# Shifting the next batch's key projection one slot later in the PE, ACT and DVE attention pipelines, with the matching prologue rearranged

A Trainium2 kernel in raw Bass, reviewed for correctness before it was run.

## The reference

~~~python
import numpy as np
import jax
import jax.numpy as jnp
def _softmax(x, axis=-1):
    return jax.nn.softmax(x, axis=axis)
def _gelu(x):
    return jax.nn.gelu(x, approximate=True)
def _silu(x):
    return jax.nn.silu(x)
def _sigmoid(x):
    return jax.nn.sigmoid(x)
def _layernorm(x, axis=-1, eps=1e-05):
    m = jnp.mean(x, axis=axis, keepdims=True)
    v = jnp.var(x, axis=axis, keepdims=True)
    return (x - m) / jnp.sqrt(v + eps)
def _scatter_add(tgt, idx, src, axis=0):
    return tgt.at[idx].add(src)
def _segment_sum(src, seg, n):
    return jax.ops.segment_sum(src, seg, n)
kernel_name = 'mk_flamingo_gated_d1_seqx_r4_484079'
def setup_inputs(seed: int=0):
    np.random.seed(seed)
    _w = jnp.asarray
    def _rec_inputs():
        import jax
        import jax.numpy as jnp
        _rk = jax.random.key(seed)
        x = -0.0002928 + 1 * jax.random.normal(jax.random.fold_in(_rk, 1), (16, 112, 256), jnp.float32)
        _lenS = 112 - jax.random.randint(jax.random.fold_in(_rk, 7), (16,), 0, max(1, 112 // 4) + 1, jnp.int32)
        _lenS2 = 375 - jax.random.randint(jax.random.fold_in(_rk, 8), (16,), 0, max(1, 375 // 4) + 1, jnp.int32)
        _ctx_1024P = jax.random.normal(jax.random.fold_in(_rk, 11), (16, 16, 256), jnp.float32)
        _ctx_1024c = jax.random.dirichlet(jax.random.fold_in(_rk, 511), 0.3 * jnp.ones((16,), jnp.float32), (16, 375))
        _ctx_1024t = jnp.einsum('bsk,bkd->bsd', _ctx_1024c, _ctx_1024P)
        _ctx_1024t = _ctx_1024t * jax.lax.rsqrt(jnp.mean(jnp.square(_ctx_1024t)) + 1e-12) * 0.953939
        ctx_1024 = -1.39393e-06 + 0.999914 * (_ctx_1024t + 0.3 * jax.random.normal(jax.random.fold_in(_rk, 611), (16, 375, 256), jnp.float32))
        fside_BxSxS2_0 = jax.random.uniform(jax.random.fold_in(_rk, 12), (16, 112, 375), jnp.float32, 0.0, 1)
        _validS = jnp.arange(112)[None, :] < _lenS[:, None]
        _validS2 = jnp.arange(375)[None, :] < _lenS2[:, None]
        _causal = jnp.tril(jnp.ones((112, 112), dtype=bool))
        mask_BxSxS2_ik1 = jnp.where(jnp.broadcast_to(_validS2[:, None, :], (16, 112, 375)), 1, 0).astype(jnp.int32)
        _g = jax.random.normal(jax.random.fold_in(_rk, 9001), (2, 1), jnp.float32)
        _g = jnp.sign(_g) * jnp.maximum(jnp.abs(_g), 1.0) + (_g == 0) * 1.0
        g_xattn = _g[0]
        g_ffn = _g[1]
        return (x, ctx_1024, fside_BxSxS2_0, mask_BxSxS2_ik1, g_xattn, g_ffn)
    x, ctx_1024, fside_BxSxS2_0, mask_BxSxS2_ik1, g_xattn, g_ffn = _rec_inputs()
    def _L0_xattn_setup():
        import jax, jax.numpy as jnp
        import numpy as np
        NUM_HEADS = 16
        HIDDEN = 256
        B, S = (2, 512)
        def _split_heads(x, H):
            b, s, d = x.shape
            return x.reshape(b, s, H, d // H).transpose(0, 2, 1, 3)
        key = jax.random.key(seed)
        ks = jax.random.split(key, 14)
        D = HIDDEN
        scale = 1.0 / np.sqrt(D)
        inp = {'query': jax.random.normal(ks[0], (B, S, D), jnp.float32), 'key_in': jax.random.normal(ks[1], (B, S, D), jnp.float32), 'value': jax.random.normal(ks[2], (B, S, D), jnp.float32), 'group_prob': jax.random.uniform(ks[3], (B, S, S), jnp.float32), 'mask': jax.random.randint(ks[4], (B, S, S), 0, 2, jnp.int32), 'wq_k': jax.random.normal(ks[5], (D, D), jnp.float32) * scale, 'wq_b': jnp.zeros((D,), jnp.float32), 'wk_k': jax.random.normal(ks[6], (D, D), jnp.float32) * scale, 'wk_b': jnp.zeros((D,), jnp.float32), 'wv_k': jax.random.normal(ks[7], (D, D), jnp.float32) * scale, 'wv_b': jnp.zeros((D,), jnp.float32), 'wo_k': jax.random.normal(ks[8], (D, D), jnp.float32) * scale, 'wo_b': jnp.zeros((D,), jnp.float32)}
        return inp
    _L0_xattn_all = _L0_xattn_setup()
    _L0_xattn_in = {k: v for k, v in _L0_xattn_all.items() if k in ('wq_k', 'wq_b', 'wk_k', 'wk_b', 'wv_k', 'wv_b', 'wo_k', 'wo_b')}
    del _L0_xattn_all
    def _L0_ffn_setup():
        import jax, jax.numpy as jnp
        import numpy as np
        D, H, O, E, TOPK = (256, 1024, 256, 8, 2)
        B, S = (4, 256)
        key = jax.random.key(seed)
        ks = jax.random.split(key, 12)
        std = 0.02
        return {'hidden_states': jax.random.normal(ks[0], (B, S, D), dtype=jnp.float32), 'norm_weight': jnp.ones((D,), dtype=jnp.float32), 'router_w': jax.random.normal(ks[1], (E, D), dtype=jnp.float32) * std, 'sw1': jax.random.normal(ks[2], (D, H), dtype=jnp.float32) * (1.0 / np.sqrt(D)), 'sb1': jnp.zeros((H,), dtype=jnp.float32), 'sw2': jax.random.normal(ks[3], (H, O), dtype=jnp.float32) * (1.0 / np.sqrt(H)), 'sb2': jnp.zeros((O,), dtype=jnp.float32), 'ew1': jax.random.normal(ks[4], (E, D, H), dtype=jnp.float32) * (1.0 / np.sqrt(D)), 'eb1': jnp.zeros((E, H), dtype=jnp.float32), 'ew2': jax.random.normal(ks[5], (E, H, O), dtype=jnp.float32) * (1.0 / np.sqrt(H)), 'eb2': jnp.zeros((E, O), dtype=jnp.float32)}
    _L0_ffn_all = _L0_ffn_setup()
    _L0_ffn_in = {k: v for k, v in _L0_ffn_all.items() if k in ('norm_weight', 'router_w', 'sw1', 'sb1', 'sw2', 'sb2', 'ew1', 'eb1', 'ew2', 'eb2')}
    del _L0_ffn_all
    return {'x': x, 'ctx_1024': ctx_1024, 'fside_BxSxS2_0': fside_BxSxS2_0, 'mask_BxSxS2_ik1': mask_BxSxS2_ik1, 'g_xattn': g_xattn, 'g_ffn': g_ffn, 'L0_xattn_wq_k': _L0_xattn_in['wq_k'], 'L0_xattn_wq_b': _L0_xattn_in['wq_b'], 'L0_xattn_wk_k': _L0_xattn_in['wk_k'], 'L0_xattn_wk_b': _L0_xattn_in['wk_b'], 'L0_xattn_wv_k': _L0_xattn_in['wv_k'], 'L0_xattn_wv_b': _L0_xattn_in['wv_b'], 'L0_xattn_wo_k': _L0_xattn_in['wo_k'], 'L0_xattn_wo_b': _L0_xattn_in['wo_b'], 'L0_ffn_norm_weight': _L0_ffn_in['norm_weight'], 'L0_ffn_router_w': _L0_ffn_in['router_w'], 'L0_ffn_sw1': _L0_ffn_in['sw1'], 'L0_ffn_sb1': _L0_ffn_in['sb1'], 'L0_ffn_sw2': _L0_ffn_in['sw2'], 'L0_ffn_sb2': _L0_ffn_in['sb2'], 'L0_ffn_ew1': _L0_ffn_in['ew1'], 'L0_ffn_eb1': _L0_ffn_in['eb1'], 'L0_ffn_ew2': _L0_ffn_in['ew2'], 'L0_ffn_eb2': _L0_ffn_in['eb2']}
def reference(x, ctx_1024, fside_BxSxS2_0, mask_BxSxS2_ik1, g_xattn, g_ffn, L0_xattn_wq_k, L0_xattn_wq_b, L0_xattn_wk_k, L0_xattn_wk_b, L0_xattn_wv_k, L0_xattn_wv_b, L0_xattn_wo_k, L0_xattn_wo_b, L0_ffn_norm_weight, L0_ffn_router_w, L0_ffn_sw1, L0_ffn_sb1, L0_ffn_sw2, L0_ffn_sb2, L0_ffn_ew1, L0_ffn_eb1, L0_ffn_ew2, L0_ffn_eb2):
    import jax
    import jax.numpy as jnp
    def _L0_xattn_ref(query, key_in, value, group_prob, mask, wq_k, wq_b, wk_k, wk_b, wv_k, wv_b, wo_k, wo_b):
        import jax, jax.numpy as jnp
        import numpy as np
        NUM_HEADS = 16
        HIDDEN = 256
        B, S = (2, 512)
        def _split_heads(x, H):
            b, s, d = x.shape
            return x.reshape(b, s, H, d // H).transpose(0, 2, 1, 3)
        H = NUM_HEADS
        dh = query.shape[-1] // H
        q = _split_heads(query @ wq_k + wq_b, H)
        k = _split_heads(key_in @ wk_k + wk_b, H)
        v = _split_heads(value @ wv_k + wv_b, H)
        logits = jnp.einsum('bhqd,bhkd->bhqk', q, k) / jnp.sqrt(jnp.asarray(dh, q.dtype))
        neg = (1.0 - mask.astype(q.dtype)) * -1000000000.0
        logits = logits + neg[:, None, :, :]
        attn = jax.nn.softmax(logits, axis=-1)
        attn = attn * group_prob[:, None, :, :]
        out = jnp.einsum('bhqk,bhkd->bhqd', attn, v)
        out = out.transpose(0, 2, 1, 3).reshape(query.shape[0], -1, H * dh)
        return out @ wo_k + wo_b
    def _L0_ffn_ref(hidden_states, norm_weight, router_w, sw1, sb1, sw2, sb2, ew1, eb1, ew2, eb2):
        import jax, jax.numpy as jnp
        import numpy as np
        D, H, O, E, TOPK = (256, 1024, 256, 8, 2)
        B, S = (4, 256)
        b, s, d = hidden_states.shape
        var = jnp.mean(jnp.square(hidden_states), axis=-1, keepdims=True)
        normed = hidden_states * jax.lax.rsqrt(var + 1e-08) * norm_weight
        shared = jnp.maximum(normed @ sw1 + sb1, 0.0) @ sw2 + sb2
        flat = normed.reshape(-1, d)
        T = flat.shape[0]
        probs = jax.nn.sigmoid(flat @ router_w.T)
        scores, idx = jax.lax.top_k(probs, TOPK)
        w = scores / (jnp.sum(scores, axis=-1, keepdims=True) + 1e-06)
        comb = jnp.zeros((T, E), dtype=flat.dtype)
        comb = comb.at[jnp.arange(T)[:, None], idx].add(w)
        h = jnp.maximum(jnp.einsum('td,edh->teh', flat, ew1) + eb1[None, :, :], 0.0)
        eo = jnp.einsum('teh,eho->teo', h, ew2) + eb2[None, :, :]
        routed = jnp.einsum('teo,te->to', eo, comb)
        return shared + routed.reshape(b, s, -1)
    x = x + jnp.tanh(g_xattn[0]) * _L0_xattn_ref(_layernorm(x, axis=-1), ctx_1024, ctx_1024, fside_BxSxS2_0, mask_BxSxS2_ik1, L0_xattn_wq_k, L0_xattn_wq_b, L0_xattn_wk_k, L0_xattn_wk_b, L0_xattn_wv_k, L0_xattn_wv_b, L0_xattn_wo_k, L0_xattn_wo_b)
    x = x + jnp.tanh(g_ffn[0]) * _L0_ffn_ref(_layernorm(x, axis=-1), L0_ffn_norm_weight, L0_ffn_router_w, L0_ffn_sw1, L0_ffn_sb1, L0_ffn_sw2, L0_ffn_sb2, L0_ffn_ew1, L0_ffn_eb1, L0_ffn_ew2, L0_ffn_eb2)
    return x
_drawn_inputs = setup_inputs
def setup_inputs(seed=0):
    import zlib
    import numpy as np
    out = dict(_drawn_inputs(seed))
    spreads = {'L0_xattn_wq_b': (0.0, 0.1),
     'L0_xattn_wk_b': (0.0, 0.1),
     'L0_xattn_wv_b': (0.0, 0.1),
     'L0_xattn_wo_b': (0.0, 0.1),
     'L0_ffn_norm_weight': (1.0, 0.2),
     'L0_ffn_sb1': (0.0, 0.1),
     'L0_ffn_sb2': (0.0, 0.1),
     'L0_ffn_eb1': (0.0, 0.1),
     'L0_ffn_eb2': (0.0, 0.1)}
    factors = {}
    for name, (base, spread) in spreads.items():
        noise = np.random.default_rng([zlib.crc32(name.encode()), seed]).standard_normal(out[name].shape)
        drawn = base * np.exp(spread * noise) if base else spread * noise
        out[name] = jnp.asarray(drawn.astype(out[name].dtype))
    for name, factor in factors.items():
        out[name] = (out[name] * factor).astype(out[name].dtype)
    return out
~~~

## The kernel before

This version passed the check below.

Parts that the change does not touch are left out, as marked.

~~~python
from contextlib import ExitStack
import concourse.bass as bass
from concourse import mybir
F32, F16, I32 = mybir.dt.float32, mybir.dt.float16, mybir.dt.int32
ALU = mybir.AluOpType
ACT = mybir.ActivationFunctionType
AX = mybir.AxisListType
P = 128
B, S, D = 16, 112, 256
S2, H = 375, 16
DH = D // H
T = B * S
NT = T // P
NTP = 8
KC = 3
KP = S2 // KC
ND = D // P
E, F = 8, 1024
NF = F // P
TILE = 256
ST = T // TILE
RT = (2 * T + E * (TILE - 1)) // TILE
ZT = -(-(RT + 2) // (B - 2))
ROWS = ZT * (B - 2) * TILE
assert ROWS >= (RT + 2) * TILE
RW = 2 * D + 4
YPAD = 4
YROWS = YPAD + 2 * T
SMALLS = 9
PROBS = 8
PREP = 4
BIAS_TILES = 2
LEAD = 3
ZEROS = B - 2
QB = 4
QC = B // QB
Q_TILES = [range(-(-c * QB * S // P), -(-(c + 1) * QB * S // P)) for c in range(QC)]
W_ORDER = (1, 0, 2, 3)
HI, LO = 0, 1
PASSES = ((HI, HI), (HI, LO), (LO, HI))
ORDER = [h + d for h in range(0, H, 4) for d in (0, 2, 1, 3)]
SLOT = 64
STACK = 3 * DH
Q_PARTS, K_PARTS = (HI, LO, HI), (HI, HI, LO)
BACK = 2
LN_EPS, RMS_EPS = 1e-5, 1e-8
BIG = 3.0e38
def flamingo_block(nc, x, ctx, gp, mask, g_xattn, g_ffn, wq, bq, wk, bk, wv, bv, wo, bo, nw, router,
# ... lines 49 to 51 left out
    k_scratch = nc.dram_tensor("k_scratch", (B, H, STACK, S2), F16, kind="Internal").ap()
    q_scratch = nc.dram_tensor("q_scratch", (H, STACK, T), F16, kind="Internal").ap()
    x_sent = nc.dram_tensor("x_sent", (ROWS, RW), F16, kind="Internal").ap()
    y_back = nc.dram_tensor("y_back", (YROWS, D), F32, kind="Internal").ap()
    with ExitStack() as st:
        def sb(name, shape, dt):
            return st.enter_context(nc.sbuf_tensor(name, shape, dt))
        def sem(name):
            return st.enter_context(nc.semaphore(name))
# ... lines 61 to 134 left out
        PAD = 2 * DH
# ... lines 136 to 138 left out
        NX = 2 * ND * F // 2 // D
        y_sb = sb("y_sb", [P, TILE // P, D], F32)
        zero = y_sb[:, :, :].rearrange("p a d -> p (a d)").bitcast(F16)
        ps = st.enter_context(nc.psum_tensor("ps", [P, 8, 512], F32))
        SC, PT, OB, PR = (0, 1), (2, 3), (4, 5), (6, 7)
# ... lines 144 to 185 left out
        SC_FREE, PROBS_FREE, PT_FREE, AT_FREE, O_FREE, Y_FREE = 2, PROBS, 2, 2, 2, 1
        def bank(n, rows, cols):
            return ps[0:rows, n, 0:cols]
        POOL_HEADS = (0, 4, 8, 12)
        NPOOL, NDVE = len(POOL_HEADS), H - len(POOL_HEADS)
# ... lines 191 to 336 left out
        def _(pool):
# ... lines 338 to 397 left out
            def step(t, p, own, ahead, more=True, last=False):
                for k, n in enumerate(POOL_HEADS):
# ... lines 400 to 412 left out
                    if not more:
                        first = (k + (len(POOL_HEADS) if last else 0)) * BIAS_TILES
                        if first < NT:
                            tiles = slice(first, min(first + BIAS_TILES, NT))
                            pool.tensor_tensor(x_sb[:, tiles], x_sb[:, tiles],
                                               bo_bc[:, :].unsqueeze(1).to_broadcast([P, tiles.stop - first, D]), ALU.add).then_inc(resid, 1)
                    if k in (2, 3) and not last:
                        take_queries(t + 1, 1 - p, k - 2)
# ... lines 421 to 451 left out
            for e in range(E):
                first = pool.value_load(tile_of[0:1, e:e + 1], min_val=e, max_val=RT)
                end = pool.value_load(tile_of[0:1, e + 1:e + 2], min_val=e + 1, max_val=RT)
                if e + 1 < E:
                    split_low(e + 2, e % 2)
                with pool.Fori(first, end) as r:
                    made, gone = pool.compute_val(2 * r + 2 * ST + 4), pool.compute_val(32 * r + 32)
                    pool.wait_ge(consts, 4)
# ... lines 460 to 467 left out
        def _(act):
# ... lines 469 to 480 left out
                                   bias=bcol[:, m:m + 1]).then_inc(q_hi, 1)
            def prep_piece(b, k, p):
                act.wait_ge(prep_mm, 7 * b + k + 1)
                if k < 2:
                    act.activation(ctxT[:, :, k].rearrange("p a (c n) -> p a c n", c=KC), turned_ctx(k)[:, :, :, 0:KP],
                                   ACT.Copy).then_inc(prep_act, 1)
                elif k < 4:
                    if not (isinstance(b, int) and b == 0):
                        act.wait_ge(k_out, 96 * b)
                    act.activation(kT[:, HI, k - 2], bank(PR[k - 2], P, S2), ACT.Identity,
                                   bias=bcol[:, k:k + 1]).then_inc(prep_act, 1)
                elif k == 6:
                    act.activation(gpT[:, p], bank(PR[1], KP, KC * S).rearrange("p (c q) -> p c q", c=KC), ACT.Copy).then_inc(prep_act, 1)
                elif k == 4:
                    if isinstance(b, int) and b == 0:
                        act.wait_ge(pad_zero, 2)
                    act.activation(head_columns(p, 0, 2), bank(PR[1], KP, 2 * D).rearrange("p (c h d) -> p c h d", c=2, h=H),
                                   ACT.Copy).then_inc(prep_act, 1)
                else:
                    act.activation(head_columns(p, 2, 3), bank(PR[0], KP, D).rearrange("p (c h d) -> p c h d", c=1, h=H),
                                   ACT.Copy).then_inc(prep_act, 1)
            def head_columns(p, first, end):
                return values_pad[p][:, first:end, 0:H * PAD].rearrange("p c (h e) -> p c h e", h=H)[:, :, :, DH:PAD]
            def take_sums(t, p):
                act.wait_ge(rT_mm, t + 1)
                act.wait_ge(o_read, t + O_FREE)
                act.activation(rT[:, :, :], turned_sums(p), ACT.Copy).then_inc(rT_made, 1)
            def split_out(t):
                act.wait_ge(o_read, t + 1 + O_FREE)
                act.activation(oT[:, HI, :, bass.ds(t * S, S)], o32[:, :, :], ACT.Copy).then_inc(oT_hi, 1)
            weights_high(W_ORDER[0])
            act.wait_ge(small_T, 1)
            act.activation(bcol[:, 0:2], bank(PR[0], P, 4)[:, 0:2], ACT.Copy, scale=0.25).then_inc(small_out, 1)
            act.activation(bcol[:, 2:4], bank(PR[0], P, 4)[:, 2:4], ACT.Copy).then_inc(small_out, 1)
            weights_high(W_ORDER[1])
            act.wait_ge(dve_ask, 1)
            act.activation(nrm[:, 1], nrm[:, 0], ACT.Sqrt).then_inc(act_gave, 1)
            for k in range(4):
                prep_piece(0, k, 0)
            turned_high(Q_TILES[0])
            turned_high(Q_TILES[1])
            queries_high(0)
            weights_high(W_ORDER[2])
            weights_high(W_ORDER[3])
            act.wait_ge(in_small, 16 * SMALLS)
            act.activation(bv_pair[:, HI], bv_in[:, :], ACT.Copy).then_inc(w_hi, 1)
            for c in range(1, QC):
                if c + 1 < QC:
                    turned_high(Q_TILES[c + 1])
                queries_high(c)
            for k in range(4, 7):
                prep_piece(0, k, 0)
            act.wait_ge(small_T, 3)
            act.activation(b1[:, :, :], bank(PT[0], P, NF * (E + 1)).rearrange("p (f e) -> p f e", f=NF), ACT.Copy).then_inc(small_out, 1)
            act.activation(routerT[:, HI], bank(PT[1], P, ND * E).rearrange("p (c e) -> p c e", c=ND), ACT.Copy).then_inc(small_out, 1)
            act.activation(gates[:, :], gates[:, :], ACT.Tanh).then_inc(act_gave, 1)
            def copy_probs(t, n):
                act.wait_ge(pt_made, 16 * t + n + 1 + PROBS_FREE)
                act.wait_ge(av_made, 8 * t + n // 2 - 1 + AT_FREE)
                act.activation(probsT[:, n % 4], bank(PT[n % 2], KP, KC * S).rearrange("p (c q) -> p c q", c=KC), ACT.Copy).then_inc(pt_copied, 1)
            pieces = {0: 1, 3: 2, 5: 3, 11: 4, 13: 5, 14: 6}
            def step(t, p, first=False, t_next=True, t_after=True):
                act.wait_ge(rr_made, t + 1)
                for n in range(H):
                    act.wait_ge(sc_read, 16 * t + n + 1 + SC_FREE)
                    act.activation(probs[:, n % PROBS], probs[:, n % PROBS], ACT.Exp, bias=negmax[:, p, n:n + 1], scale=-1.0,
                                   accum_out=rowsum[:, p, ORDER[n]:ORDER[n] + 1]).then_inc(exp_made, 1)
                    if n - LEAD + 1 in POOL_HEADS:
                        copy_probs(t, n - LEAD + 1)
                    if t_next and n in pieces:
                        prep_piece(t + 1, pieces[n], 1 - p)
                    if t_after and n == H - 1:
                        prep_piece(t + 2, 0, p)
                    if n == 6 and not first:
                        take_sums(t - 1, 1 - p)
                    if n == 10 and not first:
                        split_out(t - 1)
            prep_piece(1, 0, 1)
            step(0, 0, first=True)
            with act.Fori(0, B // 2 - 2) as i:
                step(2 * i + 1, 1)
                step(2 * i + 2, 0)
            step(B - 3, 1)
            step(B - 2, 0, t_after=False)
            step(B - 1, 1, t_next=False, t_after=False)
            take_sums(B - 1, 1)
            split_out(B - 1)
            act.wait_ge(in_w1, 16)
            act.activation(w1[:, 0, HI], w1s[:, :, :], ACT.Copy).then_inc(w1_hi, 1)
            act.wait_ge(in_w2, 16)
            act.activation(w2[:, 0, HI], w2s[:, :, :], ACT.Copy).then_inc(w2_hi, 1)
            act.wait_ge(dve_ask, 2)
            act.activation(nrm[:, 1], nrm[:, 0], ACT.Sqrt).then_inc(act_gave, 1)
            def turned(i):
                act.wait_ge(n2_T, i + 1)
                act.activation(x2T[:, :, :, i * P:(i + 1) * P].rearrange("p a c t -> p (a c) t"),
                               ps[:, i % 4, 0:D].bitcast(F16).rearrange("p (c t) -> p c t", t=P), ACT.Copy).then_inc(n2_Ts, 1)
            act.wait_ge(root_made, 1)
            for i in range(NT):
                act.wait_ge(n2_made, i + 1)
                act.activation(xpair[:, i, 0:D], xn2[:, i], ACT.Copy, scale=nrm[:, 2, i:i + 1]).then_inc(n2_hi, 1)
                if i >= 2:
                    turned(i - 2)
            turned(NT - 2)
            turned(NT - 1)
            def split_high(n, p):
                act.wait_ge(in_w1, 16 * n + 16)
                act.activation(w1[:, p, HI], w1s[:, :, :], ACT.Copy).then_inc(w1_hi, 1)
            def activate(i, e):
                for f in range(NF):
                    act.wait_ge(h_mm, NF * i + (f | 1) + 1)
                    act.activation(hid32[:, f], ps[:, f // 2 % 4, f % 2 * TILE:(f % 2 + 1) * TILE], ACT.Relu,
                                   bias=b1[:, f, e:e + 1]).then_inc(h_relu, 1)
            def take_tile(r):
                act.wait_ge(xT_mm, r + 1)
                act.activation(xT[:, :, :], ps[:, 6, 0:2 * TILE].bitcast(F16).rearrange("p (c t) -> p c t", c=2 * ND),
                               ACT.Copy).then_inc(xT_made, 1)
            def load_tile(r):
                act.dma_start(xin[:, :, :], x_sent[bass.ds(r * TILE, TILE)].rearrange("(a p) c -> p a c", p=P)).then_inc(x_in, 16)
            activate(0, E)
            split_high(1, 1)
# ... lines 602 to 609 left out
            for e in range(E):
                first = act.value_load(tile_of[0:1, e:e + 1], min_val=e, max_val=RT)
                end = act.value_load(tile_of[0:1, e + 1:e + 2], min_val=e + 1, max_val=RT)
                if e + 1 < E:
                    split_high(e + 2, e % 2)
                with act.Fori(first, end) as r:
                    activate(r + ST, e)
                    take_tile(r + 1)
# ... lines 618 to 625 left out
        def _(pe):
# ... lines 627 to 635 left out
                        mm = pe.transpose(ps[:, i % 4, c * P:(c + 1) * P], xn[:, i % NX, c * P:(c + 1) * P], ident[:, :])
                    mm.then_inc(xn_T, 1)
            def queries(c):
                pe.wait_ge(w_lo, 2)
                pe.wait_ge(xn_hi, Q_TILES[c].stop)
                pe.wait_ge(xn_lo, Q_TILES[c].stop)
                for m in range(ND):
                    if c > 0:
                        pe.wait_ge(q_lo, ND * (c - 1) + m + 1)
                    parts = [(w, a, k) for k in range(ND) for w, a in PASSES]
                    for j, (w, a, k) in enumerate(parts):
                        mm = pe.matmul(bank(OB[m], P, QB * S), wpair[:, 0, w, k, m * P:(m + 1) * P],
                                       xnT[:, a, k, c * QB * S:(c + 1) * QB * S], start=(j == 0), stop=(j == len(parts) - 1))
                    mm.then_inc(q_mm, 1)
            def turn_ctx(b, k):
                if k == 0:
                    pe.wait_ge(ctx_lo, b + 1)
                    if isinstance(b, int) and b == 0:
                        pe.wait_ge(small_out, 2)
                    else:
                        pe.wait_ge(prep_act, 7 * b - 1)
                elif not (isinstance(b, int) and b == 0):
                    pe.wait_ge(prep_act, 7 * b)
                for a in range(2):
                    for c in range(KC):
                        mm = pe.transpose(turned_ctx(k)[:, a, c, 0:KP], ctx_pair[:, a, c, k * P:(k + 1) * P], ident16[0:KP, 0:KP])
                mm.then_inc(prep_mm, 1)
            def keys(b, m, part):
                if part == 0:
                    pe.wait_ge(prep_act, 7 * b + 2)
                    if isinstance(b, int) and b == 0 and m == 0:
                        pe.wait_ge(w_lo, 1)
                for j, (w, a) in enumerate(PASSES):
                    mm = pe.matmul(bank(PR[m], P, S2), wpair[:, 1, w, part, m * P:(m + 1) * P], ctxT[:, a, part],
                                   start=(part == 0 and j == 0), stop=(part == 1 and j == 2))
                if part == 1:
                    mm.then_inc(prep_mm, 1)
            def turn_gp(b, p, n):
                pe.wait_ge(in_gp[p], 16 * n)
                pe.wait_ge(prep_act, 7 * b + 5)
                for c in range(KC):
                    mm = pe.transpose(ps[0:KP, PR[1], c * S:(c + 1) * S], gp_in[:, p, c * KP:(c + 1) * KP], ident[0:S, 0:S])
                mm.then_inc(prep_mm, 1)
            def vals(b, c, part):
                if c == 0 and part == 0:
                    pe.wait_ge(prep_lo, 2 * b + 2)
                    if isinstance(b, int) and b == 0:
                        pe.wait_ge(w_lo, 5)
                        pe.wait_ge(consts, 4)
                to = ps[0:KP, PR[0] if c == 2 else PR[1], c % 2 * D:c % 2 * D + D]
                if part == 0:
                    for a in range(2):
                        pe.matmul(to, ones16[0:1, 0:KP], bv_pair[0:1, a], start=(a == 0), stop=False)
                for j, (a, w) in enumerate(PASSES):
                    mm = pe.matmul(to, ctxT[:, a, part, c * KP:(c + 1) * KP], wpair[:, 2, w, part], start=False, stop=(part == 1 and j == 2))
                if part == 1 and c > 0:
                    mm.then_inc(prep_mm, 1)
            def prep_slot(b, n, p, loads):
                if n < 2:
                    turn_ctx(b, n)
                elif 3 <= n < 7:
                    keys(b, (n - 3) // 2, (n - 3) % 2)
                elif 9 <= n < 15:
                    vals(b, (n - 9) // 2, (n - 9) % 2)
                elif n == 15:
                    turn_gp(b, p, loads)
            def turn_sums(t, p):
                pe.wait_ge(rr_made, t + 1 + O_FREE)
                for c in range(ND):
                    mm = pe.transpose(turned_sums(p)[:, c], rrow[:, c * H // ND:(c + 1) * H // ND].rearrange("q h d -> q (h d)"),
                                      ident[0:S, 0:S])
                mm.then_inc(rT_mm, 1)
            def scores(t, n, p, loaded=None):
                h = ORDER[n]
                if n % (H // ND) == 0:
                    pe.wait_ge(k_in[p][n // (H // ND)], loaded)
                    pe.wait_ge(qb_made, 2 * t + 1 + n // (H // ND))
                pe.wait_ge(sc_read, 16 * t + n + 1)
                rows = slice(h % 2 * SLOT, h % 2 * SLOT + STACK)
                pe.matmul(bank(SC[n % 2], S, S2), qb[rows, p, h // 2], kst[rows, p, h // 2], start=True, stop=True).then_inc(sc_made, 1)
            def turn_probs(t, n):
                if n in POOL_HEADS:
                    pe.wait_ge(gp_times, NPOOL * t + by_pool(n))
                else:
                    pe.wait_ge(exp_made, 16 * t + n + 1)
                if n - 2 in POOL_HEADS:
                    pe.wait_ge(pt_copied, NPOOL * t + by_pool(n - 2))
                else:
                    pe.wait_ge(pt_read, NDVE * t + by_dve(n - 2) + PT_FREE)
                for c in range(KC):
                    mm = pe.transpose(ps[0:KP, PT[n % 2], c * S:(c + 1) * S], probs[:, n % PROBS, c * KP:(c + 1) * KP], ident[0:S, 0:S])
                mm.then_inc(pt_made, 1)
            def values(t, n, p):
                if n == 0:
                    pe.wait_ge(o_read, t + 1)
                    pe.wait_ge(prep_act, 7 * t + 7)
                pe.wait_ge(pt_read, NDVE * t + by_dve(n + 1) + PT_FREE)
                if n in POOL_HEADS or n + 1 in POOL_HEADS:
                    pe.wait_ge(pt_copied, NPOOL * t + by_pool(n + 1))
                for c in range(KC):
                    for k in (n, n + 1):
                        h = ORDER[k]
                        half, row = h // (H // ND), h % (H // ND) // 2 * PAD
                        first = h * PAD + (DH if h % 2 == 0 else 0)
                        mm = pe.matmul(ps[row:row + PAD, OB[p], half * S:(half + 1) * S], values_pad[p][:, c, first:first + PAD],
                                       probsT[:, k % 4, c], start=(h % 2 == 0 and c == 0), stop=(h % 2 == 1 and c == KC - 1))
                mm.then_inc(av_made, 1)
            pe.sem_inc(pt_made, PROBS_FREE)
            pe.sem_inc(av_made, AT_FREE)
            for n in range(7):
                prep_slot(0, n, 0, 1)
            turn_x(Q_TILES[0])
            for c in range(QC):
                if c + 1 < QC:
                    turn_x(Q_TILES[c + 1])
                queries(c)
            for n in range(7, H):
                prep_slot(0, n, 0, 1)
            pe.wait_ge(in_small, 16 * SMALLS)
            pe.wait_ge(xn_lo, NT)
            for f in range(NF):
                mm = pe.transpose(ps[:, PT[0], f * (E + 1):(f + 1) * (E + 1)], b1_in[:, f * P:(f + 1) * P], ident[0:E + 1, 0:E + 1])
            mm.then_inc(small_T, 1)
            for c in range(ND):
                mm = pe.transpose(ps[:, PT[1], c * E:(c + 1) * E], r_in[:, c * P:(c + 1) * P], ident[0:E, 0:E])
            mm.then_inc(small_T, 1)
            for n in range(LEAD + 1):
                scores(0, n, 0, 32)
            for n in range(PREP):
                prep_slot(1, n, 1, 1)
            def step(t, p, loads, loaded, loaded_next, first=False, t_next=True, t_after=True):
                for n in range(H):
                    turn_probs(t, n)
                    ahead = n + LEAD + 1
                    if ahead < H:
                        scores(t, ahead, p, loaded)
                    elif t_next:
                        scores(t + 1, ahead - H, 1 - p, loaded_next)
                    if n % 2 == 0:
                        if n > 0:
                            values(t, n - 2, p)
                        elif not first:
                            values(t - 1, H - 2, 1 - p)
                    if n == 3 and not first:
                        turn_sums(t - 1, 1 - p)
                    if n + PREP < H and t_next:
                        prep_slot(t + 1, n + PREP, 1 - p, loads)
                    if n + PREP >= H and t_after:
                        prep_slot(t + 2, n + PREP - H, p, None)
            pe.wait_ge(small_out, 4)
            pe.wait_ge(w_lo, 6)
            step(0, 0, 1, 32, 32, first=True)
            with pe.Fori(0, B // 2 - 2) as i:
                step(2 * i + 1, 1, i + 2, i * 32 + 32, i * 32 + 64)
                step(2 * i + 2, 0, i + 2, i * 32 + 64, i * 32 + 64)
            step(B - 3, 1, B // 2, 32 * B // 2 - 32, 32 * B // 2)
            step(B - 2, 0, B // 2, 32 * B // 2, 32 * B // 2, t_after=False)
            step(B - 1, 1, None, 32 * B // 2, None, t_next=False, t_after=False)
            values(B - 1, H - 2, 1)
            turn_sums(B - 1, 1)
            pe.wait_ge(oT_hi, B)
            pe.wait_ge(oT_lo, B)
            for i in range(NT):
                if i >= 2:
                    pe.wait_ge(x2_made, i - 1)
                parts = [(a, w, k) for k in range(ND) for a, w in PASSES]
                for j, (a, w, k) in enumerate(parts):
                    mm = pe.matmul(bank(OB[i % 2], P, D), oT[:, a, k, i * P:(i + 1) * P], wpair[:, 3, w, k],
                                   start=(j == 0), stop=(j == len(parts) - 1))
                mm.then_inc(pj_mm, 1)
            def route(i):
                pe.wait_ge(n2_Ts, i + 1)
                parts = [(a, w, k) for k in range(ND) for a in range(2) for w in range(2)]
                for j, (a, w, k) in enumerate(parts):
                    mm = pe.matmul(ps[:, PR[1], P + i * E:P + (i + 1) * E], x2T[:, a, k, i * P:(i + 1) * P], routerT[:, w, k],
                                   start=(j == 0), stop=(j == len(parts) - 1))
                mm.then_inc(rl_mm, 1)
            for i in range(NT):
                pe.wait_ge(n2_hi, i + 1)
                pe.wait_ge(n2_lo, i + 1)
                if i >= 4:
                    pe.wait_ge(n2_Ts, i - 3)
                for c in range(2 * ND):
                    mm = pe.transpose(ps[:, i % 4, 0:D].bitcast(F16)[:, c * P:(c + 1) * P], xpair[:, i, c * P:(c + 1) * P], ident16[:, :])
                mm.then_inc(n2_T, 1)
                if i >= 3:
                    route(i - 3)
            for i in range(NT - 3, NT):
                route(i)
            def turn_tile(r):
                pe.wait_ge(x_in, 16 * r + 16)
                for a in range(TILE // P):
                    for c in range(2 * ND):
                        mm = pe.transpose(ps[:, 6, 0:2 * TILE].bitcast(F16)[:, c * TILE + a * P:c * TILE + (a + 1) * P],
                                          xin[:, a, c * P:(c + 1) * P], ident16[:, :])
                mm.then_inc(xT_mm, 1)
            def hidden(p, rows):
                for f in range(NF):
                    parts = [(w, a, k) for k in range(ND) for w, a in PASSES]
                    for j, (w, a, k) in enumerate(parts):
                        mm = pe.matmul(ps[:, f // 2 % 4, f % 2 * TILE:(f % 2 + 1) * TILE], w1[:, p, w, k, f * P:(f + 1) * P],
                                       rows(a, k), start=(j == 0), stop=(j == len(parts) - 1))
                    mm.then_inc(h_mm, 1)
            def results(i, p):
                for a in range(TILE // P):
                    pe.wait_ge(y_made, 2 * i + a + 1)
# ... lines 842 to 869 left out
            for e in range(E):
                first = pe.value_load(tile_of[0:1, e:e + 1], min_val=e, max_val=RT)
                end = pe.value_load(tile_of[0:1, e + 1:e + 2], min_val=e + 1, max_val=RT)
                p = (e + 1) % 2
                pe.wait_ge(w1_lo, e + 2)
                pe.wait_ge(w2_lo, e + 2)
                with pe.Fori(first, end) as r:
                    pe.wait_ge(xT_made, r + 1)
                    hidden(p, lambda a, k: xT[:, a * ND + k])
# ... lines 879 to 881 left out
        def _(dve):
# ... lines 883 to 939 left out
            turned_low(Q_TILES[1])
            queries_low(0)
            weights_low(W_ORDER[2])
            weights_low(W_ORDER[3])
            dve.wait_ge(w_hi, 5)
            dve.tensor_tensor(bv_pair[:, LO], bv_in[:, :], bv_pair[:, HI], ALU.subtract).then_inc(w_lo, 1)
            for c in range(1, QC):
                if c + 2 < QC:
                    norm_x(Q_TILES[c + 2])
                if c + 1 < QC:
                    turned_low(Q_TILES[c + 1])
                queries_low(c)
            dve.wait_ge(small_out, 4)
            dve.tensor_tensor(routerT[:, LO], bank(PT[1], P, ND * E).rearrange("p (c e) -> p c e", c=ND), routerT[:, HI], ALU.subtract).then_inc(w_lo, 1)
            dve.wait_ge(act_gave, 2)
            dve.tensor_scalar(bo_bc[:, :], bo_bc[:, :], gates[:, 0:1], None, ALU.mult).then_inc(bo_made, 1)
            dve.sem_inc(sc_read, SC_FREE)
            dve.sem_inc(pt_read, PT_FREE)
            dve.sem_inc(o_read, O_FREE)
            dve.sem_inc(rr_made, O_FREE)
            def mask_scores(t, n, p):
                if n == 0:
                    dve.wait_ge(neg_made, t + 1)
                head = dve.compute_val(16 * t + n + 1)
                dve.wait_ge(neg_made, 1)
                dve.wait_ge(sc_made, head)
                dve.wait_ge(pt_made, head)
                dve.tensor_tensor_reduce(probs[:, n % PROBS], bank(SC[n % 2], S, S2), neg[:, p], -1.0, BIG, ALU.add, ALU.min,
                                         negmax[:, p, n:n + 1]).then_inc(sc_read, 1)
            def weigh(t, n, p):
                dve.wait_ge(pt_made, 16 * t + n + 1 + PROBS_FREE)
                dve.wait_ge(av_made, 8 * t + n // 2 - 1 + AT_FREE)
                dve.tensor_tensor(probsT[:, n % 4], bank(PT[n % 2], KP, KC * S).rearrange("p (c q) -> p c q", c=KC),
                                  gpT[:, p], ALU.mult).then_inc(pt_read, 1)
            def invert_sums(t, p):
                dve.wait_ge(exp_made, 16 * t + 16)
                if not (isinstance(t, int) and t == 0):
                    dve.wait_ge(rT_mm, t)
                dve.reciprocal(rinv[:, :], rowsum[:, p]).then_inc(ri_made, 1)
                dve.wait_ge(ri_made, t + 1)
                dve.tensor_copy(rrow[:, :, :], rinv[:, :].unsqueeze(2).to_broadcast([S, H, DH])).then_inc(rr_made, 1)
            def divide(t, p):
                dve.wait_ge(av_made, 8 * t + 8 + AT_FREE)
                dve.wait_ge(rT_made, t + 1)
                dve.tensor_tensor(o32[:, :, :], bank(OB[p], P, ND * S).rearrange("p (c q) -> p c q", c=ND), rT[:, :, :],
                                  ALU.mult).then_inc(o_read, 1)
            def split_out(t):
                dve.wait_ge(oT_hi, t + 1)
                cols = bass.ds(t * S, S)
                dve.tensor_tensor(oT[:, LO, :, cols], o32[:, :, :], oT[:, HI, :, cols], ALU.subtract).then_inc(oT_lo, 1)
            for n in range(LEAD):
                mask_scores(0, n, 0)
            def step(t, p, first=False, prep=True):
                for n in range(H):
                    if n + LEAD < H:
                        mask_scores(t, n + LEAD, p)
                    elif prep:
                        mask_scores(t + 1, n + LEAD - H, 1 - p)
                    if n not in POOL_HEADS:
                        weigh(t, n, p)
                    if prep and n in (1, 4):
                        keys_low(t + 1, n // 4)
                    if n == 2 and not first:
                        invert_sums(t - 1, 1 - p)
                    if n == 6 and not first:
                        divide(t - 1, 1 - p)
                    if n == 9 and not first:
                        split_out(t - 1)
            step(0, 0, first=True)
            with dve.Fori(0, B // 2 - 1) as i:
                step(2 * i + 1, 1)
                step(2 * i + 2, 0)
            step(B - 1, 1, prep=False)
            invert_sums(B - 1, 1)
            divide(B - 1, 1)
            split_out(B - 1)
            for i in range(NT):
                dve.wait_ge(pj_mm, i + 1)
                if i == 0:
                    dve.wait_ge(resid, -(-NT // BIAS_TILES))
                dve.scalar_tensor_tensor(x_sb[:, i], bank(OB[i % 2], P, D), gates[:, 0:1], x_sb[:, i], ALU.mult, ALU.add).then_inc(x2_made, 1)
                if i >= 1:
                    dve.wait_ge(x2_made, i)
                    dve.bn_stats(stats[:, i - 1], x_sb[:, i - 1])
            dve.wait_ge(x2_made, NT)
            then(dve.bn_stats(stats[:, NT - 1], x_sb[:, NT - 1]))
            for i in range(NT):
                last = dve.bn_aggr(mv[:, i], stats[:, i])
            then(last)
            then(dve.tensor_scalar(nrm[:, 4], mv[:, :, 1], LN_EPS, RMS_EPS, ALU.add, ALU.mult))
            dve.tensor_tensor(nrm[:, 0], nrm[:, 4], mv[:, :, 1], ALU.add).then_inc(dve_ask, 1)
            def center(tiles):
                for i in tiles:
                    dve.scalar_tensor_tensor(xn2[:, i], x_sb[:, i], mv[:, i, 0:1], nw_bc[:, :], ALU.subtract, ALU.mult).then_inc(n2_made, 1)
            center(range(2))
            inverse_root(3)
            dve.sem_inc(root_made, 1)
            center(range(2, NT))
            for i in range(NT):
                dve.wait_ge(n2_hi, i + 1)
                dve.scalar_tensor_tensor(xpair[:, i, D:2 * D], xn2[:, i], nrm[:, 2, i:i + 1], xpair[:, i, 0:D],
                                         ALU.mult, ALU.subtract).then_inc(n2_lo, 1)
            dve.wait_ge(rl_mm, NT)
            dve.wait_ge(sum_zero, E + 3)
            logit = ps[:, PR[1], P:P + NT * E].rearrange("p (i e) -> p i e", e=E)
            def spread(col):
                return col.unsqueeze(2).to_broadcast([P, NT, E])
            def choose(src, n):
                then(dve.tensor_reduce(top[:, n], src, AX.X, ALU.max))
                then(dve.tensor_tensor(rt[:, 3], src, spread(top[:, n]), ALU.is_equal))
                then(dve.tensor_tensor(rt[:, 3], rt[:, 3], order[:, :].unsqueeze(1).to_broadcast([P, NT, E]), ALU.mult))
                then(dve.tensor_reduce(top[:, 2 + n], rt[:, 3], AX.X, ALU.max))
                then(dve.tensor_tensor(rt[:, n], rt[:, 3], spread(top[:, 2 + n]), ALU.is_equal))
            def running(buf, n, pad, steps):
                for k in range(steps):
                    src, to = buf(k % 2), buf((k + 1) % 2)
                    then(dve.tensor_tensor(to[:, pad:pad + n], src[:, pad:pad + n], src[:, pad - 2 ** k:pad - 2 ** k + n], ALU.add))
            choose(logit, 0)
            then(dve.scalar_tensor_tensor(rt[:, 2], rt[:, 0], -BIG, logit, ALU.mult, ALU.add))
            choose(rt[:, 2], 1)
            then(dve.tensor_tensor(before[:, 0, NTP:NTP + NT], rt[:, 0], rt[:, 1], ALU.add))
# ... lines 1061 to 1123 left out
            for e in range(E):
                first = dve.value_load(tile_of[0:1, e:e + 1], min_val=e, max_val=RT)
                end = dve.value_load(tile_of[0:1, e + 1:e + 2], min_val=e + 1, max_val=RT)
                if e + 1 < E:
                    split_high(e + 2, e % 2)
                with dve.Fori(first, end) as r:
                    split_hidden(r + ST)
                    dve.wait_ge(words_taken, r + 1)
# ... lines 1132 to 1144 left out
_INS = ['x', 'ctx_1024', 'fside_BxSxS2_0', 'mask_BxSxS2_ik1', 'g_xattn', 'g_ffn', 'L0_xattn_wq_k', 'L0_xattn_wq_b',
# ... lines 1146 to 1148 left out
_OUTS = [((B, S, D), 'float32')]
def kernel(**inputs):
# ... lines 1151 to 1156 left out
    for name in _INS:
        a = _np.ascontiguousarray(inputs[name])
        arrays[f"in_{name}_dram"] = a
        args.append(nc.dram_tensor(f"in_{name}_dram", a.shape, _mybir.dt.from_np(a.dtype), kind="ExternalInput").ap())
    for i, (shape, dtype) in enumerate(_OUTS):
        dt = _mybir.dt.from_np(_np.dtype(dtype))
        args.append(nc.dram_tensor(f"out_{i}_dram", shape, dt, kind="ExternalOutput").ap())
# ... lines 1164 to 1168 left out
~~~

## The change

While batch t runs attention, the kernel interleaves the preparation of later batches: the key projections, value projections and turned group probabilities of batch t+1, then the context transposes of batch t+2. The change moves the four key-projection slots from 3–6 to 4–7. The first key matmul, which waits for ScalarE's copy of the second context half, then no longer sits at the end of the previous step and stalls PE. ScalarE's key copies and VectorE's first low-part subtraction move later to match, and batch 1's context transposes go ahead of the first scores in the prologue.

~~~diff
--- before.py
+++ after.py
@@ -537,9 +537,9 @@
             def copy_probs(t, n):
                 act.wait_ge(pt_made, 16 * t + n + 1 + PROBS_FREE)
                 act.wait_ge(av_made, 8 * t + n // 2 - 1 + AT_FREE)
                 act.activation(probsT[:, n % 4], bank(PT[n % 2], KP, KC * S).rearrange("p (c q) -> p c q", c=KC), ACT.Copy).then_inc(pt_copied, 1)
-            pieces = {0: 1, 3: 2, 5: 3, 11: 4, 13: 5, 14: 6}
+            pieces = {0: 1, 4: 2, 6: 3, 11: 4, 13: 5, 14: 6}
             def step(t, p, first=False, t_next=True, t_after=True):
                 act.wait_ge(rr_made, t + 1)
                 for n in range(H):
                     act.wait_ge(sc_read, 16 * t + n + 1 + SC_FREE)
@@ -692,10 +692,10 @@
                     mm.then_inc(prep_mm, 1)
             def prep_slot(b, n, p, loads):
                 if n < 2:
                     turn_ctx(b, n)
-                elif 3 <= n < 7:
-                    keys(b, (n - 3) // 2, (n - 3) % 2)
+                elif 4 <= n < 8:
+                    keys(b, (n - 4) // 2, (n - 4) % 2)
                 elif 9 <= n < 15:
                     vals(b, (n - 9) // 2, (n - 9) % 2)
                 elif n == 15:
                     turn_gp(b, p, loads)
@@ -741,16 +741,16 @@
                                        probsT[:, k % 4, c], start=(h % 2 == 0 and c == 0), stop=(h % 2 == 1 and c == KC - 1))
                 mm.then_inc(av_made, 1)
             pe.sem_inc(pt_made, PROBS_FREE)
             pe.sem_inc(av_made, AT_FREE)
-            for n in range(7):
+            for n in range(8):
                 prep_slot(0, n, 0, 1)
             turn_x(Q_TILES[0])
             for c in range(QC):
                 if c + 1 < QC:
                     turn_x(Q_TILES[c + 1])
                 queries(c)
-            for n in range(7, H):
+            for n in range(8, H):
                 prep_slot(0, n, 0, 1)
             pe.wait_ge(in_small, 16 * SMALLS)
             pe.wait_ge(xn_lo, NT)
             for f in range(NF):
@@ -758,12 +758,12 @@
             mm.then_inc(small_T, 1)
             for c in range(ND):
                 mm = pe.transpose(ps[:, PT[1], c * E:(c + 1) * E], r_in[:, c * P:(c + 1) * P], ident[0:E, 0:E])
             mm.then_inc(small_T, 1)
+            for n in range(2):
+                prep_slot(1, n, 1, 1)
             for n in range(LEAD + 1):
                 scores(0, n, 0, 32)
-            for n in range(PREP):
-                prep_slot(1, n, 1, 1)
             def step(t, p, loads, loaded, loaded_next, first=False, t_next=True, t_after=True):
                 for n in range(H):
                     turn_probs(t, n)
                     ahead = n + LEAD + 1
@@ -777,8 +777,11 @@
                         elif not first:
                             values(t - 1, H - 2, 1 - p)
                     if n == 3 and not first:
                         turn_sums(t - 1, 1 - p)
+                    if first and n == 0:
+                        for m in range(2, PREP):
+                            prep_slot(t + 1, m, 1 - p, loads)
                     if n + PREP < H and t_next:
                         prep_slot(t + 1, n + PREP, 1 - p, loads)
                     if n + PREP >= H and t_after:
                         prep_slot(t + 2, n + PREP - H, p, None)
@@ -996,9 +999,9 @@
                     elif prep:
                         mask_scores(t + 1, n + LEAD - H, 1 - p)
                     if n not in POOL_HEADS:
                         weigh(t, n, p)
-                    if prep and n in (1, 4):
+                    if prep and n in (2, 4):
                         keys_low(t + 1, n // 4)
                     if n == 2 and not first:
                         invert_sums(t - 1, 1 - p)
                     if n == 6 and not first:
~~~

## The check

The check is the build for the chip, then a run in the instruction-level simulator with its race detector on. The run must end, and the outputs must be finite and agree with the reference within bounds. The ways it can end:

A. it passes
B. a data race: two accesses to the same memory (SBUF, PSUM or DRAM) that nothing orders, a PSUM bank conflict among them
C. a semaphore race: a wait that different increments can meet, or an increment or clear that is not ordered with a wait and can change what the wait sees
D. deadlock or hang: instructions wait on each other for ever, whether the build finds the cycle, the simulator stops, or the run times out
E. NaN or inf turns up in an output or on the way
F. wrong values: finite, but they differ from the reference by more than the check allows
G. a read of memory that was never written or still holds another tile's data, or an access out of bounds
H. the build refuses the kernel: no space, an operand or instruction that the hardware rules do not allow, or a check of the builder such as low-precision accumulation
I. the chip stops the program with an error

## The review, before the run

**Slot arithmetic.** `keys(b, (n - 4) // 2, (n - 4) % 2)` still yields (0,0), (0,1), (1,0), (1,1). Slots 2, 3 and 8 are now empty, so the new `first and n == 0` loop emits nothing. Batch 0 gets slots 0–7 and then 8–15. Batch 1 gets 0–1 in the prologue and 4–15 in step 0. Batch 15 gets 0–3 in step 13 and 4–15 in step 14. `prep_mm` still rises by 7 per batch in the same order, so `act.wait_ge(prep_mm, 7 * b + k + 1)` meets the same producers. In DVE, `n // 4` for n = 2 and 4 gives 0 and 1.

**Prologue deadlock.** `turn_ctx(1, 0)` and `turn_ctx(1, 1)` now precede `scores(0, …)`. They wait for `prep_act` 6 and 7. ACT supplies those from `prep_piece(0, 4..6)`, before its `small_T` wait and before any score. `ctx_lo` 2 is made in code not shown. It cannot need an exponential: even in the old order ACT ran `prep_piece(1, 0, 1)` before `step(0)`, and that already needed this transpose. A dependence on DVE's masking of batch 0 alone is conceivable but unlikely.

**Steady-state cycle, first key half.**
- PE n=0 waits for `prep_act` 7(t+1)+2, which is ACT piece 1 after exp 0.
- Slot 5 at PE n=1 gives `prep_mm` 7(t+1)+3.
- ACT takes it at n=4, after exp 4, which needs `mask_scores(t, 4)` from DVE n=1.
- DVE's `keys_low(t+1, 0)` at n=2 waits for that piece, after `mask_scores(t, 5)` and `weigh(t, 2)`. Nothing on the path needs later DVE work.

**Sums.** `invert_sums(t-1)` now follows that wait in the same DVE trip. PE needs it only at n=3 for `turn_sums`, after slot 5. ACT's step-start `rr_made` wait concerns batch t-2. No cycle.

**Second key half, the tightest place.**
- Piece 3 moves to ACT n=6, behind `copy_probs(t, 4)`.
- That copy needs `turn_probs(t, 4)`, hence Pool's head 4, `weigh(t, 2)`, and PE past n=3 including `turn_sums`.
- It also needs `values(t, 0)` from PE n=2.
- DVE has finished `weigh(t, 3)` and `mask_scores(t, 7)` before it blocks in `keys_low(t+1, 1)` at n=4, so exp 6 and `turn_probs(t, 4)` can proceed.
- PE blocks at n=5 in `vals` on `prep_lo` 2(t+1)+2, after everything the copy needs. The chain resolves.
- What remains is Pool's hidden work between heads 0 and 4. It would have to wait on key piece 3 to close a cycle. Its visible duties (queries at k=2,3, residual) do not.

**PSUM banks.** PR[0] and PR[1] hold context, keys, values and gp in turn. Keys wait until both context copies are read (7b+2). `vals` waits for both DVE reads through `prep_lo`. `turn_gp` waits for piece 4, and the next `turn_ctx` calls wait for 7b-1 and 7b. The Trainium skill's PSUM page says two engines on one bank and quadrant collide even when both only read. ACT's piece 2 and DVE's `keys_low` share PR[0]. The hidden `keys_low` must already wait on `prep_act`, since it ran ahead of ACT before as well.

**Accumulation.** The same page says a `first_mm` matmul clears the bank's written bits. Between the two parts of a key group PE writes only the SC, PT and OB banks, so the partial sum survives.

**Buffer reuse.** `kT` HI is guarded by `k_out >= 96 * b`. `ctxT` is overwritten only after a later `prep_mm` from the in-order PE. `probs`, `probsT`, `qb` and `kst` keep their waits. Moving keys later weakens what `exp_made`, `pt_read` and `pt_copied` imply, but every visible consumer of key results waits explicitly on `prep_act`, `prep_mm` or `prep_lo`, or, in `scores`, on `k_in`.

**Numerics and build.** Same operands, shapes and per-group order. The waits inside the loops are the same kind of expression.

Least trust: piece 3 behind `copy_probs(t, 4)`, because part of Pool's step is not visible.

A 81%, B 4%, C 2%, D 9%, E 1%, F 1%, G 1%, H 1%, I 0%.

Forecast: A.

## The result

The version passed the check.

## An earlier try

An earlier version of this change deadlocked:

~~~text
DeadlockException: Deadlock detected!
simulate(): machine quiescent with 32 timeline(s) still parked — deadlock:
  core 0 I-1555: parked on SemWait { wait: SyncWait { sync_type: semaphore, id: 142, ant_name: Some("prep_mm"), wait_mode: sem_ge_imm, wait_value: Some(4), wait_reg: None }, receive_overhead_ns: 8 }
  core 0 I-1557: parked on DeviceAcquire { device: Engine { engine: Activation, component: WAIT_STAGE }, role: OTHER, parts: DeviceParts { mask: 65535, mode: 0 } }
  core 0 I-1559: parked on DeviceAcquire { device: Engine { engine: Activation, component: WAIT_STAGE }, role: OTHER, parts: DeviceParts { mask: 65535, mode: 0 } }
  core 0 I-1561: parked on DeviceAcquire { device: Engine { engine: Activation, component: WAIT_STAGE }, role: OTHER, parts: DeviceParts { mask: 65535, mode: 0 } }
  core 0 I-1563: parked on DeviceAcquire { device: Engine { engine: Activation, component: WAIT_STAGE }, role: OTHER, parts: DeviceParts { mask: 65535, mode: 0 } }
  core 0 I-1565: parked on DeviceAcquire { device: Engine { engine: Activation, component: WAIT_STAGE }, role: OTHER, parts: DeviceParts { mask: 65535, mode: 0 } }
[cut]
~~~

From that version to this one:

~~~diff
--- before.py
+++ after.py
@@ -532,38 +532,36 @@
                 prep_piece(0, k, 0)
             act.wait_ge(small_T, 3)
             act.activation(b1[:, :, :], bank(PT[0], P, NF * (E + 1)).rearrange("p (f e) -> p f e", f=NF), ACT.Copy).then_inc(small_out, 1)
             act.activation(routerT[:, HI], bank(PT[1], P, ND * E).rearrange("p (c e) -> p c e", c=ND), ACT.Copy).then_inc(small_out, 1)
             act.activation(gates[:, :], gates[:, :], ACT.Tanh).then_inc(act_gave, 1)
             def copy_probs(t, n):
                 act.wait_ge(pt_made, 16 * t + n + 1 + PROBS_FREE)
                 act.wait_ge(av_made, 8 * t + n // 2 - 1 + AT_FREE)
                 act.activation(probsT[:, n % 4], bank(PT[n % 2], KP, KC * S).rearrange("p (c q) -> p c q", c=KC), ACT.Copy).then_inc(pt_copied, 1)
-            pieces = {4: 2, 6: 3, 11: 4, 13: 5, 14: 6}
+            pieces = {0: 1, 4: 2, 6: 3, 11: 4, 13: 5, 14: 6}
             def step(t, p, first=False, t_next=True, t_after=True):
                 act.wait_ge(rr_made, t + 1)
                 for n in range(H):
                     act.wait_ge(sc_read, 16 * t + n + 1 + SC_FREE)
                     act.activation(probs[:, n % PROBS], probs[:, n % PROBS], ACT.Exp, bias=negmax[:, p, n:n + 1], scale=-1.0,
                                    accum_out=rowsum[:, p, ORDER[n]:ORDER[n] + 1]).then_inc(exp_made, 1)
                     if n - LEAD + 1 in POOL_HEADS:
                         copy_probs(t, n - LEAD + 1)
                     if t_next and n in pieces:
                         prep_piece(t + 1, pieces[n], 1 - p)
                     if t_after and n == H - 1:
                         prep_piece(t + 2, 0, p)
-                        prep_piece(t + 2, 1, p)
                     if n == 6 and not first:
                         take_sums(t - 1, 1 - p)
                     if n == 10 and not first:
                         split_out(t - 1)
             prep_piece(1, 0, 1)
-            prep_piece(1, 1, 1)
             step(0, 0, first=True)
             with act.Fori(0, B // 2 - 2) as i:
                 step(2 * i + 1, 1)
                 step(2 * i + 2, 0)
             step(B - 3, 1)
             step(B - 2, 0, t_after=False)
             step(B - 1, 1, t_next=False, t_after=False)
             take_sums(B - 1, 1)
             split_out(B - 1)
@@ -738,54 +736,57 @@
                     for k in (n, n + 1):
                         h = ORDER[k]
                         half, row = h // (H // ND), h % (H // ND) // 2 * PAD
                         first = h * PAD + (DH if h % 2 == 0 else 0)
                         mm = pe.matmul(ps[row:row + PAD, OB[p], half * S:(half + 1) * S], values_pad[p][:, c, first:first + PAD],
                                        probsT[:, k % 4, c], start=(h % 2 == 0 and c == 0), stop=(h % 2 == 1 and c == KC - 1))
                 mm.then_inc(av_made, 1)
             pe.sem_inc(pt_made, PROBS_FREE)
             pe.sem_inc(av_made, AT_FREE)
-            for n in range(7):
+            for n in range(8):
                 prep_slot(0, n, 0, 1)
             turn_x(Q_TILES[0])
             for c in range(QC):
                 if c + 1 < QC:
                     turn_x(Q_TILES[c + 1])
                 queries(c)
-            for n in range(7, H):
+            for n in range(8, H):
                 prep_slot(0, n, 0, 1)
             pe.wait_ge(in_small, 16 * SMALLS)
             pe.wait_ge(xn_lo, NT)
             for f in range(NF):
                 mm = pe.transpose(ps[:, PT[0], f * (E + 1):(f + 1) * (E + 1)], b1_in[:, f * P:(f + 1) * P], ident[0:E + 1, 0:E + 1])
             mm.then_inc(small_T, 1)
             for c in range(ND):
                 mm = pe.transpose(ps[:, PT[1], c * E:(c + 1) * E], r_in[:, c * P:(c + 1) * P], ident[0:E, 0:E])
             mm.then_inc(small_T, 1)
-            for n in range(PREP):
+            for n in range(2):
                 prep_slot(1, n, 1, 1)
             for n in range(LEAD + 1):
                 scores(0, n, 0, 32)
             def step(t, p, loads, loaded, loaded_next, first=False, t_next=True, t_after=True):
                 for n in range(H):
                     turn_probs(t, n)
                     ahead = n + LEAD + 1
                     if ahead < H:
                         scores(t, ahead, p, loaded)
                     elif t_next:
                         scores(t + 1, ahead - H, 1 - p, loaded_next)
                     if n % 2 == 0:
                         if n > 0:
                             values(t, n - 2, p)
                         elif not first:
                             values(t - 1, H - 2, 1 - p)
                     if n == 3 and not first:
                         turn_sums(t - 1, 1 - p)
+                    if first and n == 0:
+                        for m in range(2, PREP):
+                            prep_slot(t + 1, m, 1 - p, loads)
                     if n + PREP < H and t_next:
                         prep_slot(t + 1, n + PREP, 1 - p, loads)
                     if n + PREP >= H and t_after:
                         prep_slot(t + 2, n + PREP - H, p, None)
             pe.wait_ge(small_out, 4)
             pe.wait_ge(w_lo, 6)
             step(0, 0, 1, 32, 32, first=True)
             with pe.Fori(0, B // 2 - 2) as i:
                 step(2 * i + 1, 1, i + 2, i * 32 + 32, i * 32 + 64)
@@ -993,20 +994,20 @@
                 mask_scores(0, n, 0)
             def step(t, p, first=False, prep=True):
                 for n in range(H):
                     if n + LEAD < H:
                         mask_scores(t, n + LEAD, p)
                     elif prep:
                         mask_scores(t + 1, n + LEAD - H, 1 - p)
                     if n not in POOL_HEADS:
                         weigh(t, n, p)
-                    if prep and n in (2, 5):
-                        keys_low(t + 1, n // 5)
+                    if prep and n in (2, 4):
+                        keys_low(t + 1, n // 4)
                     if n == 2 and not first:
                         invert_sums(t - 1, 1 - p)
                     if n == 6 and not first:
                         divide(t - 1, 1 - p)
                     if n == 9 and not first:
                         split_out(t - 1)
             step(0, 0, first=True)
             with dve.Fori(0, B // 2 - 1) as i:
                 step(2 * i + 1, 1)
~~~

## Which parts matter

Each of these was run through the same check:

- the change without its part at lines 541 to 541 (from `pieces = {0: 1, 3: 2, 5: 3, 11: 4, 13: 5, 14: 6}`) of the kernel before: passed the check
- the change without its part at lines 696 to 697 (from `elif 3 <= n < 7:`) of the kernel before: passed the check
- the change without its part at lines 745 to 745 (from `for n in range(7):`) of the kernel before: deadlocked ("DeadlockException: Deadlock detected! / simulate(): machine quiescent with 32 timeline(s) still parked — deadlock: /   core 0 I-1555: parked on SemWait { wait: SyncWait { sync_type: semaphore, id: 142, ant_name: Some("prep_mm"), wait_mode: sem_ge_imm, wait_value: Some(4), wait_reg: None }, receive_overhead_ns: 8 }")

## Why

**The prologue's eight slots.** This is the place that the runs decide.
- Keys now occupy slots 4–7. `keys` raises `prep_mm` only when `part == 1`, so batch 0 counts 1 and 2 from `turn_ctx`, 3 from slot 5 and 4 from slot 7.
- On ACT, `prep_piece(0, 3, 0)` waits for `7 * b + k + 1` = 4. In code order it stands before `turned_high(Q_TILES[0])`.
- On PE, `for n in range(8):` issues slot 7 before `turn_x` and `queries`, and `queries(0)` waits on `pe.wait_ge(xn_hi, Q_TILES[c].stop)`.

So ACT gets its fourth count before PE needs ACT's query work. That `turned_high` raises `xn_hi` is read from its name and place; its body is left out.

With `range(7)` in the first loop and `range(8, H)` in the second, slot 7 is in neither loop. That run deadlocked on `prep_mm` with `wait_value: Some(4)`. The earlier try kept the loops at 7 and 7, so slot 7 was issued but stood behind the queries. It parked on the same wait and the same instruction, I-1555. In that try ACT waits at piece 3. By the code order, PE stands earlier than slot 7, in the loop that runs `turn_x` and `queries`, and waits for work that comes only after piece 3. The printed dump is cut before any line that shows where PE waits.

**Batch 1's transposes before the first scores.** They need `prep_act` 6 and 7. ACT raises these in `for k in range(4, 7)`, before `step(0, 0, first=True)`, from `prep_mm` counts that PE issued earlier. No exponential is needed, so moving them ahead of `scores(0, n, 0, 32)` closes no cycle. The raise of `ctx_lo` is left out; the pass covers it.

**Slots 2 and 3 in step 0.** With keys at 4–7 the new loop under `if first and n == 0` emits nothing. In the run without lines 696–697, slot 3 is a key slot and that loop issues it after the first scores, where ACT's piece 1, behind exp 0, can serve it. That run passed. Putting such a slot before the scores was not run; it would wait for piece 1, which waits for exp 0, which needs the scores.

**Steady state.**
- First half: slot 4 at PE n=0 needs piece 1 at ACT n=0. Slot 5 at PE n=1 feeds piece 2 at ACT n=4. Exp 4 needs `mask_scores(t, 4)` from DVE n=1, ahead of `keys_low` at n=2.
- Second half: slot 7 at PE n=3 feeds piece 3 at ACT n=6, behind `copy_probs(t, 4)`. That copy needs `turn_probs(t, 4)` at PE n=4 and `values(t, 0)` at PE n=2. Both come before PE's `prep_lo` wait at n=5.

Restoring ACT's old positions 3 and 5 also passed, so ACT's new positions are not needed to pass this check.

**The accumulation group.** `turn_sums(t - 1, 1 - p)` at PE n=3 now falls between slots 6 and 7, the two parts of `keys(·, 1)` in PR[1]. A start-flag write into PR[1] there would clear the bits of a half-finished sum. The bank of `turned_sums` is in lines left out. The outputs agreed with the reference, so the sum survived.

**Not settled.** The runs do not show Pool's waits before head 4, where `keys_low` waits, or whether the earlier try's other positions would have passed with the prologue mended. No run shows whether the change saves time.

## On a chip

No chip run is shown. The Trainium skill's page on PSUM says that two engines on one bank and quadrant at once raise an error and can spoil data, even when both only read, and here ScalarE's key copies read the PR banks, as VectorE's `keys_low`, whose body is left out, presumably does. The wait that orders them is not visible; the evidence for it is that the check found no race.

## The review in hindsight

The forecast was right. The step that decided it is in the slot arithmetic: "Batch 0 gets slots 0–7 and then 8–15." It covers the loop line whose change, when left out, deadlocks. The review counted it but did not say why it matters: ACT's `prep_piece(0, 3, 0)` stands before `turned_high(Q_TILES[0])`, and PE's `queries` wait on `xn_hi`, so slot 7 must precede PE's first wait on that ACT work. Its section "Prologue deadlock" looked only at batch 1's transposes, and it gave least trust to piece 3 behind `copy_probs(t, 4)`, which passed, as did ACT's old position for that piece.

One claim was firmer than the visible code allowed: "Between the two parts of a key group PE writes only the SC, PT and OB banks". The visible step shows that `turn_sums` at n=3 now falls between slots 6 and 7, and the bank of `turned_sums` is not visible. The review should have named that new neighbour and marked the bank as unseen. The pass shows the conclusion held.

Its observation that slots 2, 3 and 8 are empty, so the new loop emits nothing, was correct.

## What to carry to other kernels

When a numbered slot schedule is shifted, recheck every prologue that runs a prefix of the slots: each slot that raises a count must still stand before the producer's first wait on work that the other engine does after waiting for that count. Write out the semaphore value after each slot and place it beside the other engine's code order. Also list what the shift newly puts between the first and last matmul of an accumulation group, and check which bank it writes.
